# A change to a kernel

A Trainium2 kernel in raw Bass. Each change is traced through the code before it is run; then its result is given, and at the end why.

## The reference

~~~python
import numpy as np
import jax
import jax.numpy as jnp
def _softmax(x, axis=-1):
    return jax.nn.softmax(x, axis=axis)
def _gelu(x):
    return jax.nn.gelu(x, approximate=True)
def _silu(x):
    return jax.nn.silu(x)
def _sigmoid(x):
    return jax.nn.sigmoid(x)
def _layernorm(x, axis=-1, eps=1e-05):
    m = jnp.mean(x, axis=axis, keepdims=True)
    v = jnp.var(x, axis=axis, keepdims=True)
    return (x - m) / jnp.sqrt(v + eps)
def _scatter_add(tgt, idx, src, axis=0):
    return tgt.at[idx].add(src)
def _segment_sum(src, seg, n):
    return jax.ops.segment_sum(src, seg, n)
kernel_name = 'mk_seq_postln_d1_jaxref_r8_235fc1'
def setup_inputs(seed: int=0):
    np.random.seed(seed)
    _w = jnp.asarray
    def _L0_attn_setup():
        import jax, jax.numpy as jnp
        import numpy as np
        B, N, D, H = (4, 256, 128, 8)
        HD = D // H
        TEMPER = 1.0
        LN_EPS = 1e-05
        def _leaky(x):
            return jnp.where(x > 0, x, 0.01 * x)
        key = jax.random.key(seed)
        ks = jax.random.split(key, 6)
        return {'h': jax.random.normal(ks[0], (B, N, D), dtype=jnp.float32), 'Wl': jax.random.normal(ks[1], (D, D), dtype=jnp.float32) * D ** (-0.5), 'Wr': jax.random.normal(ks[2], (D, D), dtype=jnp.float32) * D ** (-0.5), 'att_l': jax.random.normal(ks[3], (1, HD), dtype=jnp.float32) * HD ** (-0.5), 'att_r': jax.random.normal(ks[4], (1, HD), dtype=jnp.float32) * HD ** (-0.5), 'Wf': jax.random.normal(ks[5], (D, D), dtype=jnp.float32) * D ** (-0.5), 'ln_gamma': jnp.ones((D,), dtype=jnp.float32), 'ln_beta': jnp.zeros((D,), dtype=jnp.float32)}
    _L0_attn_in = _L0_attn_setup()
    def _L0_ffn_setup():
        import jax, jax.numpy as jnp
        import numpy as np
        D_MODEL = 128
        D_HIDDEN = 512
        NUM_BANKS = 16
        NUM_SELECTED = 2
        key = jax.random.key(seed)
        ks = jax.random.split(key, 7)
        s = 0.02
        return {'tensor': jax.random.normal(ks[0], (4, 128, D_MODEL), dtype=jnp.float32), 'Wr': jax.random.normal(ks[1], (D_MODEL, NUM_BANKS), dtype=jnp.float32) * s, 'br': jnp.zeros((NUM_BANKS,), dtype=jnp.float32), 'W1': jax.random.normal(ks[2], (NUM_BANKS, D_MODEL, D_HIDDEN), dtype=jnp.float32) * s, 'b1': jnp.zeros((NUM_BANKS, D_HIDDEN), dtype=jnp.float32), 'W2': jax.random.normal(ks[3], (NUM_BANKS, D_HIDDEN, D_MODEL), dtype=jnp.float32) * s, 'b2': jnp.zeros((NUM_BANKS, D_MODEL), dtype=jnp.float32)}
    _L0_ffn_in = _L0_ffn_setup()
    _d = {'L0_attn_h': _L0_attn_in['h'], 'L0_attn_Wl': _L0_attn_in['Wl'], 'L0_attn_Wr': _L0_attn_in['Wr'], 'L0_attn_att_l': _L0_attn_in['att_l'], 'L0_attn_att_r': _L0_attn_in['att_r'], 'L0_attn_Wf': _L0_attn_in['Wf'], 'L0_attn_ln_gamma': _L0_attn_in['ln_gamma'], 'L0_attn_ln_beta': _L0_attn_in['ln_beta'], 'L0_ffn_Wr': _L0_ffn_in['Wr'], 'L0_ffn_br': _L0_ffn_in['br'], 'L0_ffn_W1': _L0_ffn_in['W1'], 'L0_ffn_b1': _L0_ffn_in['b1'], 'L0_ffn_W2': _L0_ffn_in['W2'], 'L0_ffn_b2': _L0_ffn_in['b2']}
    _x0 = _d['L0_attn_h']
    _d['L0_attn_h'] = jax.random.normal(jax.random.fold_in(jax.random.key(seed), 1), (8, 256, 128), dtype=_x0.dtype)
    del _x0
    return _d
def reference(L0_attn_h, L0_attn_Wl, L0_attn_Wr, L0_attn_att_l, L0_attn_att_r, L0_attn_Wf, L0_attn_ln_gamma, L0_attn_ln_beta, L0_ffn_Wr, L0_ffn_br, L0_ffn_W1, L0_ffn_b1, L0_ffn_W2, L0_ffn_b2):
    def _L0_attn_ref(h, Wl, Wr, att_l, att_r, Wf, ln_gamma, ln_beta):
        import jax, jax.numpy as jnp
        import numpy as np
        B, N, D, H = (4, 256, 128, 8)
        HD = D // H
        TEMPER = 1.0
        LN_EPS = 1e-05
        def _leaky(x):
            return jnp.where(x > 0, x, 0.01 * x)
        b, n, d = h.shape
        fl = (h @ Wl.T).reshape(b, n, H, HD).transpose(0, 2, 1, 3)
        fr = (h @ Wr.T).reshape(b, n, H, HD).transpose(0, 2, 1, 3)
        sl = jnp.einsum('bhnd,d->bhn', _leaky(fl), att_l[0])
        sr = jnp.einsum('bhnd,d->bhn', _leaky(fr), att_r[0])
        score = (sl[:, :, :, None] + sr[:, :, None, :]) / TEMPER
        p = jax.nn.softmax(score, axis=-1)
        ctx = jnp.einsum('bhnm,bhmd->bhnd', p, fr)
        h_sa = ctx.transpose(0, 2, 1, 3).reshape(b, n, d)
        fh = h_sa @ Wf.T
        y = h + fh
        mu = jnp.mean(y, axis=-1, keepdims=True)
        var = jnp.mean(jnp.square(y - mu), axis=-1, keepdims=True)
        return (y - mu) * jax.lax.rsqrt(var + LN_EPS) * ln_gamma + ln_beta
    def _L0_ffn_ref(tensor, Wr, br, W1, b1, W2, b2):
        import jax, jax.numpy as jnp
        import numpy as np
        D_MODEL = 128
        D_HIDDEN = 512
        NUM_BANKS = 16
        NUM_SELECTED = 2
        logits = jnp.einsum('bsd,de->bse', tensor, Wr) + br
        probs = jax.nn.softmax(logits, axis=-1)
        topv, topi = jax.lax.top_k(probs, NUM_SELECTED)
        gate = jnp.sum(jax.nn.one_hot(topi, NUM_BANKS, dtype=tensor.dtype) * topv[..., None], axis=-2)
        h = jax.nn.relu(jnp.einsum('bsd,edh->bseh', tensor, W1) + b1)
        y = jnp.einsum('bseh,ehm->bsem', h, W2) + b2
        out = jnp.einsum('bse,bsem->bsm', gate, y)
        return out
    x = L0_attn_h
    x = _layernorm(x + _L0_attn_ref(x, L0_attn_Wl, L0_attn_Wr, L0_attn_att_l, L0_attn_att_r, L0_attn_Wf, L0_attn_ln_gamma, L0_attn_ln_beta), axis=-1)
    x = _layernorm(x + _L0_ffn_ref(x, L0_ffn_Wr, L0_ffn_br, L0_ffn_W1, L0_ffn_b1, L0_ffn_W2, L0_ffn_b2), axis=-1)
    return x
_drawn_inputs = setup_inputs
def setup_inputs(seed=0):
    import zlib
    import numpy as np
    out = dict(_drawn_inputs(seed))
    spreads = {'L0_attn_ln_gamma': (1.0, 0.2),
     'L0_attn_ln_beta': (0.0, 0.1),
     'L0_ffn_br': (0.0, 0.619),
     'L0_ffn_b1': (0.0, 0.8),
     'L0_ffn_b2': (0.0, 0.625)}
    factors = {'L0_attn_Wl': 8.0,
     'L0_attn_att_l': 8.0,
     'L0_ffn_Wr': 3.81,
     'L0_ffn_W1': 7.143,
     'L0_ffn_W2': 5.526}
    for name, (base, spread) in spreads.items():
        noise = np.random.default_rng([zlib.crc32(name.encode()), seed]).standard_normal(out[name].shape)
        drawn = base * np.exp(spread * noise) if base else spread * noise
        out[name] = jnp.asarray(drawn.astype(out[name].dtype))
    for name, factor in factors.items():
        out[name] = (out[name] * factor).astype(out[name].dtype)
    return out
~~~

## The kernel

This version passes the check below. Parts that the changes do not touch are left out, as marked.

~~~python
import numpy as np
import concourse.bass as bass
from concourse import mybir
from contextlib import ExitStack
P = 128
B, N, D = 8, 256, 128
H, HD = 8, 16
E, F = 16, 512
TOK = B * N
NT = TOK // P
NCH = 4
TC = NT // NCH
CW = TC * P
FC = F // P
K2 = 2
# ... lines 16 to 24 stand in the diff
          ("turn", 12.46), ("mix", 15.87), ("norm1", 19.86), ("norm2", 22.79), ("turn_x1", 24.56),
          ("logits", 28.31), ("rank", 28.74), ("dispatch0", 31.76), ("dispatch1", 33.76), ("dispatch2", 35.76),
          ("dispatch3", 37.76))
STARTS = (0, 6.12, 14.12, 22.12)
ORDER = [(j, name) for _, j, name in sorted((STARTS[j] + at, j, name) for name, at in STAGES for j in range(NCH))]
def columns(widths):
    at, out = 0, {}
    for name, w in widths:
        out[name] = (at, at + w)
        at += w
    return out, at
# ... lines 36 to 43 stand in the diff
    def put(name, a):
        where, (lo, hi) = (c0, CCOLS0[name]) if name in CCOLS0 else (c, CCOLS[name])
        where[:, lo:hi] = a
    p = np.arange(P)[:, None]
    e = np.arange(E)
    put("same_head", p // HD == np.arange(D)[None] // HD)
    put("head_of", p // HD == np.arange(H)[None])
    put("head_first", p == HD * np.arange(H)[None])
    put("ident", p == np.arange(P)[None])
    put("before", p < np.arange(P)[None])
# ... lines 54 to 66 stand in the diff
    f32, bf16, f16 = mybir.dt.float32, mybir.dt.bfloat16, mybir.dt.float16
    i32, u32 = mybir.dt.int32, mybir.dt.uint32
    ALU, ACT, AX = mybir.AluOpType, mybir.ActivationFunctionType, mybir.AxisListType.X
    ctx = ExitStack()
    with ctx:
        def sb(name, shape, dt=f32):
            return ctx.enter_context(nc.sbuf_tensor(name, shape, dt))
        def sem(name):
            return ctx.enter_context(nc.semaphore(name))
        par0, par, con0, con = sb("par0", [P, PW0]), sb("par", [P, PW]), sb("con0", [P, CWID0]), sb("con", [P, CWID])
        views = {}
        for t, cols in ((par0, PCOLS0), (par, PCOLS), (con0, CCOLS0), (con, CCOLS)):
            for name, (lo, hi) in cols.items():
                views[name] = t[:, lo:hi]
        h_sb = sb("h_sb", [P, NT, D])
        ht_sb = sb("ht_sb", [D, TOK])
# ... lines 83 to 87 left out
        ones_bf = sb("ones_bf", [P, P], bf16)
# ... lines 89 to 91 left out
        h_beta = sb("h_beta", [P, NT, D])
        gates = sb("gates", [P, 2, NT, E])
# ... lines 94 to 119 left out
        x1_rows = sb("x1_rows", [P, NT, W])
        x1t = sb("x1t", [D, 2, CW])
        lg = sb("lg", [P, NT, E])
        top = sb("top", [P, NT, 8])
        topi = sb("topi", [P, NT, 8], u32)
        pick = sb("pick", [P, NT, K2, E])
        both = sb("both", [P, NT, E], bf16)
        exin = sb("exin", [P, NT, E + 1])
        exo = sb("exo", [P, NT, E + 1])
        esum = sb("esum", [P, NT])
        g12 = sb("g12", [P, NT, K2])
# ... lines 131 to 138 stand in the diff
        endt = sb("endt", [P, E])
# ... lines 140 to 147 stand in the diff
        bank = sb("bank", [1, Q + DEPTH], i32)
        dst = sb("dst", [P, Q], i32)
        xg = sb("xg", [P, DEPTH, W])
# ... lines 151 to 158 stand in the diff
        x1 = x1_rows[:, :, 0:D]
        ya, yb, res = h_sb, ht_sb[:, :].rearrange("p (t d) -> p t d", d=D), h_beta
        bk = [ctx.enter_context(nc.psum_tensor(f"bank{i}", [P, 512], f32)) for i in range(8)]
        ps_fr, ps_fl, ps_sr, ps_row, ps_g, ps_mix, ps_rt = bk[0:2], bk[2], bk[3], bk[4], bk[5], bk[6], bk[7]
        ps_sl, ps_stat = ps_row[:, 0:32], ps_row[:, 32:64]
        ps_lg, ps_rank, ps_count = ps_rt[:, 0:64], ps_rt[:, 128:208], ps_rt[:, 192:208]
        ps_tiles, ps_byq, ps_gt, ps_bias = bk[3], bk[2], bk[1], bk[2:4]
        ps_h, ps_x, ps_y = (bk[0:2], bk[2:4]), (bk[4], bk[7]), bk[5:7]
        par0_in, par_in, con0_in, con_in = sem("par0_in"), sem("par_in"), sem("con0_in"), sem("con_in")
        h_in = [sem(f"h_in{j}") for j in range(NCH)]
        ht_in = [sem(f"ht_in{j}") for j in range(NCH)]
# ... lines 170 to 177 stand in the diff
        sr_ready, negmax_ready, col_ready, csumd_ready = (
            sem("sr_ready"), sem("negmax_ready"), sem("col_ready"), sem("csumd_ready"))
        sl_ready, g_ready, g_copied = sem("sl_ready"), sem("g_ready"), sem("g_copied")
        d1_ready, row_ready = sem("d1_ready"), sem("row_ready")
        scale_ready, scale_t_ready, scale_t_copied = sem("scale_ready"), sem("scale_t_ready"), sem("scale_t_copied")
        fh_ready, y_ready = sem("fh_ready"), sem("y_ready")
        mv_ready = [sem(f"mv_ready{n}") for n in range(3)]
        rstd_ready = [sem(f"rstd_ready{n}") for n in range(3)]
        centred, x1_low, x1_high = sem("centred"), sem("x1_low"), sem("x1_high")
        x1t_ready, x1t_copied = sem("x1t_ready"), sem("x1t_copied")
# ... lines 188 to 195 stand in the diff
            sem("gates_ready"), sem("gates_turned"), sem("gates_t_ready"), sem("bias_ready"), sem("base_ready"))
        x_in = [sem(f"x_in{k}") for k in range(DEPTH)]
        scattered = [sem(f"scattered{k}") for k in range(DEPTH)]
        xt_done, xt_copied, dst_ready = sem("xt_done"), sem("xt_copied"), sem("dst_ready")
        w1_ready, up_low, up_high = sem("w1_ready"), sem("up_low"), sem("up_high")
        relu_dve, relu_act = sem("relu_dve"), sem("relu_act")
        down_done, yo_ready = sem("down_done"), sem("yo_ready")
        ya_in = [sem(f"ya_in{j}") for j in range(NCH)]
        yb_in = [sem(f"yb_in{j}") for j in range(NCH)]
        y1_scaled, y2_added, y1_added, res_ready, last_halves, out_done = (
            sem("y1_scaled"), sem("y2_added"), sem("y1_added"), sem("res_ready"), sem("last_halves"), sem("out_done"))
# ... lines 207 to 209 left out
        yb_v = y_rows[0:TOK, :].rearrange("(b p u) d -> p b (u d)", p=P, u=2)
        ya_v = y_rows[TOK:2 * TOK, :].rearrange("(b p u) d -> p b (u d)", p=P, u=2)
# ... lines 212 to 217 left out
        def loop(engine, step):
            full = Q // DEPTH
            for k in range(DEPTH):
                step(k, k, 0)
            with engine.Fori(1, full) as i:
                for k in range(DEPTH):
                    step(DEPTH * i + k, k, i)
            for q in range(DEPTH * full, Q):
                step(q, q % DEPTH, full)
# ... lines 227 to 233 left out
        def _(sp):
            sp.dma_start(par0[:, :], first_params[:, :]).then_inc(par0_in, 16)
            for j in range(NCH):
                sp.dma_start(ht_sb[:, j * CW:(j + 1) * CW], h_t[:, j * CW:(j + 1) * CW]).then_inc(ht_in[j], 16)
            for j in range(NCH):
                sp.dma_start(by_batch(h_sb, j), h_v[:, 2 * j:2 * j + 2, :]).then_inc(h_in[j], 16)
            for e in range(0, E, 4):
                sp.dma_start(w1_sb[:, e * F:(e + 4) * F], w1[:, e * F:(e + 4) * F]).then_inc(w_in, 16)
                sp.dma_start(w2_sb[:, e * F:(e + 4) * F], w2[:, e * F:(e + 4) * F]).then_inc(w_in, 16)
            sp.dma_start(b1_sb[:, :], b1[:, :]).then_inc(b_in, 16)
            sp.wait_ge(b2_cleared, 1)
# ... lines 245 to 260 stand in the diff
                sp.dma_start(xg[:, k, :], x_rows[bass.ds(at, P), :]).then_inc(x_in[k], 16)
            loop(sp, fetch)
            for k in range(DEPTH):
                sp.wait_ge(scattered[k], 16 * len(range(k, Q, DEPTH)))
            for j in range(NCH):
                sp.dma_start(by_batch(ya, j), ya_v[:, 2 * j:2 * j + 2, :]).then_inc(ya_in[j], 16)
                sp.dma_start(by_batch(yb, j), yb_v[:, 2 * j:2 * j + 2, :]).then_inc(yb_in[j], 16)
            for j in range(NCH):
                sp.wait_ge(res_ready, j + 1)
                if j >= NCH - 2:
                    sp.wait_ge(last_halves, j - NCH + 3)
                sp.dma_start(out_v[:, 2 * j:2 * j + 2, :], by_batch(res, j)).then_inc(out_done, 16)
            sp.wait_ge(out_done, 16 * NCH)
        @block.scalar
        def _(act):
# ... lines 276 to 289 left out
            def factors(j):
# ... lines 291 to 294 left out
                for b in range(2):
                    nc.scalar.activation(col[:, s, b * N:(b + 1) * N], ps_sr[:, b * N:(b + 1) * N], ACT.Exp,
                                         bias=stat[:, j, b:b + 1],
                                         accum_out=stat[:, j, 2 + b:3 + b]).then_inc(col_ready, 1)
# ... lines 299 to 319 left out
            def turn_x1(j):
                act.wait_ge(x1t_ready, j + 1)
                nc.scalar.activation(x1t[:, j % 2, :], ps_rt[:, :], ACT.Copy).then_inc(x1t_copied, 1)
            def rank(j):
                act.wait_ge(exin_ready, j + 1)
# ... lines 325 to 335 stand in the diff
                e = act.snap(held[k % 2], min_val=0, max_val=E - 1)
                nc.scalar.activation(w1_now[:, k % 2, :], w1_sb[:, bass.ds(e * F, F)], ACT.Copy).then_inc(w1_ready, 1)
            def relu_high(q, k):
                act.wait_ge(up_high, q + 1)
                if not known(q) or q >= 2:
                    act.wait_ge(down_done, q - 1)
                for c in range(FC // 2, FC):
                    ins = nc.scalar.activation(hid[:, k % 2, c, :],
                                               ps_h[k % 2][1][:, (c % 2) * P:(c % 2 + 1) * P], ACT.Relu,
                                               bias=by_q[:, c, bass.ds(q, 1)])
# ... lines 346 to 350 left out
            def step(q, k, i):
                if not known(q) or q + 1 < Q:
# ... lines 353 to 365 left out
        def _(pool):
            links = [0]
            def link(ins):
                links[0] += 1
                ins.then_inc(pool_link, 1)
                pool.wait_ge(pool_link, links[0])
# ... lines 372 to 381 stand in the diff
                if n == 0:
                    nc.gpsimd.tensor_tensor(rstd[:, n, j, :], ve[:, n, j, :], views["minus_half"],
                                            ALU.pow).then_inc(rstd_ready[n], 1)
                    return
                link(nc.gpsimd.tensor_tensor(rstd[:, n, j, :], ve[:, n, j, :], views["minus_half"], ALU.pow))
                nc.gpsimd.tensor_tensor(shift[:, n, j, :], negmean[:, n, j, :], rstd[:, n, j, :],
                                        ALU.mult).then_inc(rstd_ready[n], 1)
            def project(j):
                s = j % 2
                pool.wait_ge(pos_l_ready, j + 1)
                nc.gpsimd.tensor_tensor(leaky_l[:, s, :], leaky_l[:, s, :], neg_l[:, s, :],
                                        ALU.subtract).then_inc(leaky_l_ready, 1)
# ... lines 394 to 397 left out
                nc.gpsimd.tensor_tensor(h_beta[:, tiles(j), :], h_sb[:, tiles(j), :],
                                        views["beta"].unsqueeze(1).to_broadcast([P, TC, D]),
                                        ALU.add).then_inc(hbeta_ready, 1)
# ... lines 401 to 404 left out
            def dispatch(t):
                def scatter(j):
                    if t == 0:
                        pool.wait_ge(x1_low, j + 1)
# ... lines 409 to 414 stand in the diff
                                                     bass.IndirectOffsetOnAxis(ap=slot[:, k:k + 1], axis=0),
                                                     x1_rows[:, TC * j + t, :], None).then_inc(dispatched, 16)
                return scatter
            in_order(project=project, mix=mix, norm1=norm1, dispatch0=dispatch(0), dispatch1=dispatch(1),
                     dispatch2=dispatch(2), dispatch3=dispatch(3))
            for q in range(Q):
                pool.wait_ge(yo_ready, q + 1)
                nc.gpsimd.indirect_dma_start(y_rows[:, :], bass.IndirectOffsetOnAxis(ap=dst[:, q:q + 1], axis=0),
                                             yo[:, q % DEPTH, :], None).then_inc(scattered[q % DEPTH], 16)
            def add_y1(j):
                pool.wait_ge(y1_scaled, j + 1)
                pool.wait_ge(y2_added, j + 1)
                nc.gpsimd.tensor_tensor(ya[:, tiles(j), :], ya[:, tiles(j), :], yb[:, tiles(j), :],
                                        ALU.add).then_inc(y1_added, 1)
# ... lines 429 to 435 left out
        def _(dve):
            links = [0]
            def link(ins):
                links[0] += 1
                ins.then_inc(dve_link, 1)
                dve.wait_ge(dve_link, links[0])
            dve.wait_ge(par0_in, 16)
            dve.wait_ge(con0_in, 16)
            nc.vector.tensor_scalar(att_r_blk[:, :], views["same_head"], views["att_r"], None, ALU.mult)
            nc.vector.tensor_scalar(att_l_blk[:, :], views["head_of"], views["att_l"], None,
                                    ALU.mult).then_inc(blocks_ready, 1)
            def project(j):
# ... lines 448 to 451 left out
                if j == 0:
                    dve.wait_ge(con_in, 16)
                    nc.vector.tensor_copy(before_bf[:, :], views["before"]).then_inc(before_ready, 1)
# ... lines 455 to 458 left out
            def factors(j):
                s = j % 2
                for b in range(2):
                    dve.wait_ge(col_ready, 2 * j + b + 1)
                    ins = nc.vector.scalar_tensor_tensor(junk[:, b, :], col[:, s, b * N:(b + 1) * N], 1.0,
                                                         ps_fr[s][:, b * N:(b + 1) * N], ALU.mult, ALU.mult,
                                                         accum_out=csum[:, j, b:b + 1])
                link(ins)
                if j >= 2:
                    dve.wait_ge(g_ready, j - 1)
                nc.vector.tensor_tensor(csumd[:, s, :, :], views["head_of"].unsqueeze(1).to_broadcast([D, 2, H]),
                                        csum[:, j, :].unsqueeze(2).to_broadcast([D, 2, H]), ALU.mult)
                nc.vector.tensor_tensor(statd[:, s, :, :], views["head_first"].unsqueeze(1).to_broadcast([D, 4, H]),
                                        stat[:, j, :].unsqueeze(2).to_broadcast([D, 4, H]),
                                        ALU.mult).then_inc(csumd_ready, 1)
# ... lines 474 to 477 left out
            def weigh(j):
# ... lines 479 to 484 left out
                nc.vector.tensor_tensor(quad(d1[:, :]), quad(d0[:, :]), negr, ALU.subtract).then_inc(d1_ready, 1)
            def scales(j):
# ... lines 487 to 491 left out
                nc.vector.tensor_tensor(scale[:, s, :, :].rearrange("p t h -> p (t h)"), row[:, :], rden[:, :],
                                        ALU.mult).then_inc(scale_ready, 1)
            def moments(n, x, j):
# ... lines 495 to 500 left out
                if n:
                    nc.vector.tensor_scalar(negmean[:, n, j, :], mv[:, n, j, :, 0], -1.0, None, ALU.mult)
                nc.vector.tensor_scalar(ve[:, n, j, :], mv[:, n, j, :, 1], LN_EPS, None,
                                        ALU.add).then_inc(mv_ready[n], 1)
            def mix(j):
                dve.wait_ge(h_in[j], 16)
                dve.wait_ge(fh_ready, j + 1)
                nc.vector.tensor_tensor(x1[:, tiles(j), :], by_tile(ps_mix), h_sb[:, tiles(j), :],
                                        ALU.add).then_inc(y_ready, 1)
# ... lines 510 to 513 left out
                for t in range(TC):
                    ins = nc.vector.scalar_tensor_tensor(x1[:, TC * j + t, :], x1[:, TC * j + t, :],
                                                         mv[:, 0, j, t, 0:1], views["gamma"], ALU.subtract, ALU.mult)
                ins.then_inc(centred, 1)
            def norm1(j):
# ... lines 519 to 521 left out
                for t in range(TC):
                    ins = nc.vector.scalar_tensor_tensor(x1[:, TC * j + t, :], x1[:, TC * j + t, :],
                                                         rstd[:, 0, j, t:t + 1], h_beta[:, TC * j + t, :],
                                                         ALU.mult, ALU.add)
                link(ins)
                moments(1, x1, j)
            def norm2(j):
                dve.wait_ge(rstd_ready[1], j + 1)
                for t in range(TC // 2):
                    ins = nc.vector.tensor_scalar(x1[:, TC * j + t, :], x1[:, TC * j + t, :], mv[:, 1, j, t, 0:1],
                                                  rstd[:, 1, j, t:t + 1], ALU.subtract, ALU.mult)
                ins.then_inc(x1_low, 1)
            def logits(j):
                T = tiles(j)
                dve.wait_ge(lg_ready, j + 1)
                link(nc.vector.tensor_tensor(lg[:, T, :], ps_lg.rearrange("p (t e) -> p t e", t=TC),
                                             views["gate_b"].unsqueeze(1).to_broadcast([P, TC, E]), ALU.add))
                for t in range(TC * j, TC * (j + 1)):
                    ins = nc.vector.max(top[:, t, :], lg[:, t, :])
                link(ins)
                for t in range(TC * j, TC * (j + 1)):
                    ins = nc.vector.max_index(topi[:, t, :], top[:, t, :], lg[:, t, :])
                link(ins)
                link(nc.vector.tensor_tensor(
                    pick[:, T, :, :], views["iota_e"].unsqueeze(1).unsqueeze(1).to_broadcast([P, TC, K2, E]),
                    topi[:, T, 0:K2].unsqueeze(3).to_broadcast([P, TC, K2, E]), ALU.is_equal))
                nc.vector.tensor_tensor(both[:, T, :], pick[:, T, 0, :], pick[:, T, 1, :],
                                        ALU.add).then_inc(both_ready, 1)
                nc.vector.tensor_tensor(exin[:, T, 0:E], lg[:, T, :], top[:, T, 0:1].to_broadcast([P, TC, E]),
                                        ALU.subtract)
                nc.vector.tensor_tensor(exin[:, T, E:E + 1], top[:, T, 1:2], top[:, T, 0:1],
                                        ALU.subtract).then_inc(exin_ready, 1)
                nc.vector.tensor_copy(x1_rows[:, T, D + 1:D + 2], topi[:, T, 0:1])
            def rank(j):
                T = tiles(j)
                T2 = slice(TC * K2 * j, TC * K2 * (j + 1))
                dve.wait_ge(rank_ready, j + 1)
                nc.vector.tensor_tensor(
                    rsel[:, :, :, :], pick[:, T, :, :],
                    ps_rank[:, 0:TC * E].rearrange("p (t e) -> p t e", t=TC).unsqueeze(2)
                    .to_broadcast([P, TC, K2, E]), ALU.mult).then_inc(rank_read, 1)
                dve.wait_ge(rank_read, j + 1)
                ranks = rankf[:, j % 2, :]
                link(nc.vector.tensor_reduce(ranks, rsel[:, :, :, :].rearrange("p t k e -> p (t k) e"), AX, ALU.add))
                nc.vector.scalar_tensor_tensor(slot[:, T2].rearrange("p (t k) -> p t k", k=K2), topi[:, T, 0:K2],
# ... lines 567 to 574 stand in the diff
                link(nc.vector.tensor_reduce(esum[:, T], exo[:, T, 0:E], AX, ALU.add))
                link(nc.vector.reciprocal(g12[:, T, 0], esum[:, T]))
                link(nc.vector.tensor_tensor(g12[:, T, 1], exo[:, T, E], g12[:, T, 0], ALU.mult))
            in_order(project=project, scores=scores, factors=factors, weigh=weigh, scales=scales, mix=mix, norm1=norm1,
                     norm2=norm2, logits=logits, rank=rank)
            link(nc.vector.tensor_reduce(ntl[:, :], by_bank(cmp), AX, ALU.add))
# ... lines 581 to 600 stand in the diff
            link(nc.vector.tensor_tensor(gates[:, 0, :, :], pick[:, :, 0, :],
                                         g12[:, :, 0:1].to_broadcast([P, NT, E]), ALU.mult))
            link(nc.vector.tensor_tensor(gates[:, 1, :, :], pick[:, :, 1, :],
                                         g12[:, :, 1:2].to_broadcast([P, NT, E]), ALU.mult))
            nc.vector.tensor_tensor(gates[:, 0, :, :], gates[:, 0, :, :], gates[:, 1, :, :],
                                    ALU.add).then_inc(gates_ready, 1)
# ... lines 607 to 612 left out
            def relu_low(q, k, c):
                if c == 0:
                    dve.wait_ge(up_low, q + 1)
                nc.vector.tensor_scalar(hid[:, k % 2, c, :], ps_h[k % 2][0][:, c * P:(c + 1) * P],
                                        by_q[:, c, bass.ds(q, 1)], 0.0, ALU.add, ALU.max).then_inc(relu_dve, 1)
            def copy_y(q, k, i):
                dve.wait_ge(down_done, q + 1)
                if not known(q) or q >= DEPTH:
                    dve.wait_ge(scattered[k], 16 * i)
                nc.vector.tensor_copy(yo[:, k, :], ps_y[k % 2][:, 0:D]).then_inc(yo_ready, 1)
# ... lines 623 to 639 stand in the diff
            relu_low(0, 0, 0)
# ... lines 641 to 646 stand in the diff
                    copy_xt(q + 2, k + 2)
                more = not known(q) or q + 1 < Q
                n = 2 if not known(q) or q + 2 < Q else 1
                if k % 2:
                    index_parts(q + 1, (k + 1) % DEPTH, n)
                if more:
                    relu_low(q + 1, k + 1, 0)
                if k % 2:
                    index_rows(q + 1, (k + 1) % DEPTH, n)
# ... lines 656 to 663 stand in the diff
                nc.vector.tensor_tensor(base[:, tiles(j), :], by_tile(ps_bias[j % 2]), x1[:, tiles(j), :],
                                        ALU.add).then_inc(base_ready, 1)
            def add_y2(j):
                dve.wait_ge(yb_in[j], 16)
                for t in range(TC * j, TC * (j + 1)):
                    ins = nc.vector.scalar_tensor_tensor(yb[:, t, :], yb[:, t, :], g12[:, t, 1:2], base[:, t, :],
                                                         ALU.mult, ALU.add)
# ... lines 671 to 681 left out
            for j in range(NCH - 2, NCH):
                dve.wait_ge(rstd_ready[2], j + 1)
                for t in range(TC // 2):
                    ins = nc.vector.tensor_scalar(res[:, TC * j + t, :], ya[:, TC * j + t, :], mv[:, 2, j, t, 0:1],
                                                  rstd[:, 2, j, t:t + 1], ALU.subtract, ALU.mult)
                ins.then_inc(last_halves, 1)
        @block.tensor
        def _(pe):
            ident = views["ident"]
            def project(j):
# ... lines 692 to 698 left out
                nc.tensor.matmul(ps_fr[s][:, :], views["wr_t"], rows, start=True, stop=True).then_inc(fr_ready, 1)
                if j:
                    pe.wait_ge(pos_l_ready, j)
                nc.tensor.matmul(ps_fl[:, :], views["wl_t"], rows, start=True, stop=True).then_inc(fl_ready, 1)
# ... lines 703 to 710 left out
            def weigh(j):
# ... lines 712 to 725 left out
                for b in range(2):
                    ins = nc.tensor.matmul(ps_g[0:H, b * D:(b + 1) * D], csumd[:, s, b, :], views["wf_t"],
                                           start=True, stop=True)
                ins.then_inc(g_ready, 1)
            def turn(j):
# ... lines 731 to 736 left out
                for t in range(TC):
                    ins = nc.tensor.transpose(ps_mix[0:H, t * P:(t + 1) * P], scale[:, s, t, :], ident)
# ... lines 739 to 747 left out
            def turn_x1(j):
# ... lines 749 to 752 left out
                for t in range(TC):
                    ins = nc.tensor.transpose(ps_rt[:, t * P:(t + 1) * P], x1[:, TC * j + t, :], ident)
                ins.then_inc(x1t_ready, 1)
            def logits(j):
                pe.wait_ge(x1t_copied, j + 1)
                for t in range(TC):
                    ins = nc.tensor.matmul(ps_lg[:, E * t:E * (t + 1)], x1t[:, j % 2, t * P:(t + 1) * P],
                                           views["gate_w"], start=True, stop=True)
                ins.then_inc(lg_ready, 1)
            def rank(j):
# ... lines 763 to 773 stand in the diff
                ins.then_inc(rank_ready, 1)
            in_order(project=project, scores=scores, weigh=weigh, turn=turn, mix=mix, turn_x1=turn_x1, logits=logits,
                     rank=rank)
            pe.wait_ge(row_bank_ready, 1)
# ... lines 778 to 784 stand in the diff
            for c in range(FC + 1):
                which = b1_sb[:, c * P:(c + 1) * P] if c < FC else views["bank_no"][0:E, :]
                ins = nc.tensor.matmul(ps_byq[:, c * Q:(c + 1) * Q], which, bank_hot[:, :], start=True, stop=True)
            ins.then_inc(by_q_summed, 1)
            pe.wait_ge(gates_ready, 1)
            for j in range(NCH):
                ins = nc.tensor.transpose(ps_gt[0:TC * E, j * P:(j + 1) * P],
                                          gates[:, 0, tiles(j), :].rearrange("p t e -> p (t e)"), ident)
            ins.then_inc(gates_turned, 1)
            held = [pe.alloc_register(f"pe_bank{k}") for k in range(2)]
            def turn_x(q, k, i):
                pe.wait_ge(x_in[k % DEPTH], 16 * (i + 1))
                nc.tensor.transpose(ps_x[k % 2][:, 0:P], xg[:, k % DEPTH, 0:D], ident).then_inc(xt_done, 1)
            def up(q, k):
                pe.wait_ge(xt_copied, q + 1)
                pe.wait_ge(w1_ready, q + 1)
                for c in range(FC):
# ... lines 802 to 807 left out
            def down(q, k):
                e = pe.snap(held[k % 2], min_val=0, max_val=E - 1)
                pe.wait_ge(relu_dve, 2 * (q + 1))
                for c in range(FC):
                    if c == FC // 2:
                        pe.wait_ge(relu_act, q + 1)
                    ins = nc.tensor.matmul(ps_y[k % 2][:, 0:D], hid[:, k % 2, c, :],
                                           w2_sb[:, bass.ds(e * F + c * P, P)], start=c == 0, stop=c == FC - 1)
# ... lines 816 to 821 left out
            def step(q, k, i):
                if not known(q) or q + 2 < Q:
                    turn_x(q + 2, k + 2, i + (k + 2) // DEPTH)
                if not known(q) or q + 1 < Q:
                    up(q + 1, k + 1)
                pe.reg_load(held[k % 2], bank[0:1, bass.ds(q, 1)])
# ... lines 828 to 835 left out
def kernel(L0_attn_h, L0_attn_Wl, L0_attn_Wr, L0_attn_att_l, L0_attn_att_r, L0_attn_Wf, L0_attn_ln_gamma,
# ... lines 837 to 839 left out
    a = [np.asarray(x) for x in (L0_attn_h, L0_attn_Wl, L0_attn_Wr, L0_attn_att_l, L0_attn_att_r, L0_attn_Wf,
# ... lines 841 to 843 left out
    def rows(v):
        return np.broadcast_to(v.reshape(1, -1), (P, v.size))
    c0, c = shape_constants()
    ins = {
        "h": h,
        "h_t": h.reshape(B, P, 2, D).transpose(3, 0, 2, 1).reshape(D, TOK),
        "first_params": np.concatenate([wr.T, wl.T, np.tile(att_r.reshape(-1), H)[:, None],
                                        np.tile(att_l.reshape(-1), H)[:, None]], axis=1),
# ... lines 852 to 859 left out
    ins = {k: np.ascontiguousarray(v) for k, v in ins.items()}
# ... lines 861 to 863 left out
    x_rows = nc.dram_tensor("x_rows", (XROWS, W), mybir.dt.float32, kind="Internal").ap()
# ... lines 865 to 868 left out
~~~

## The check

Each version is built for the chip and then run in the instruction-level simulator with its race detector on. The run must end, and the outputs must be finite and agree with the reference within bounds. A version can fail by a data race, a semaphore race, a deadlock, NaN or inf, wrong values, a read of memory that it has not written, or a refusal by the build. The simulator fills memory that was never written with NaN and refuses most reads of bytes that still belong to an earlier tile.

## Change 1, to the kernel above

~~~diff
--- before.py
+++ after.py
@@ -16,9 +16,8 @@
 Q = (TOK * K2 + E * (P - 1)) // P
 LN_EPS = 1e-5
 REGION = TOK + P
-REG_T = REGION // P
-XROWS = E * REGION + P
-W = D + 3
+XROWS = E * REGION
+W = D + 2
 DEPTH = 4
 YROWS = K2 * TOK + Q * P
 STAGES = (("project", 0), ("scores", 5.82), ("factors", 5.92), ("weigh", 8.96), ("scales", 10.96),
@@ -36,8 +35,8 @@
 PCOLS0, PW0 = columns([("wr_t", D), ("wl_t", D), ("att_r", 1), ("att_l", 1)])
 PCOLS, PW = columns([("wf_t", D), ("gamma", D), ("beta", D), ("gate_w", E), ("gate_b", E)])
 CCOLS0, CWID0 = columns([("same_head", D), ("head_of", H), ("head_first", H)])
-CCOLS, CWID = columns([("ident", P), ("before", P), ("token", NT), ("iota_e", E), ("bank_no", P), ("dump", Q), ("pad_row", 3),
-                       ("region", E), ("bank_before", E * E), ("tile_floor", E * E), ("tile", 1), ("start", E),
+CCOLS, CWID = columns([("ident", P), ("before", P), ("token", NT), ("iota_e", E), ("bank_no", P), ("dump", Q),
+                       ("region", E), ("bank_before", E * E), ("tile_floor", E * E), ("tile", 1), ("upturned", 1),
                        ("minus_half", TC)])
 def shape_constants():
     c0, c = np.zeros((P, CWID0), np.float32), np.zeros((P, CWID), np.float32)
@@ -54,13 +53,12 @@
     put("token", N * (np.arange(NT)[None] // 2) + 2 * p + np.arange(NT)[None] % 2)
     put("iota_e", e[None])
     put("bank_no", p)
-    put("dump", P * np.arange(Q)[None])
-    put("pad_row", np.concatenate([K2 * TOK + p, np.full_like(p, -1), np.ones_like(p)], axis=1))
-    put("region", REGION * e[None])
+    put("dump", K2 * TOK + P * np.arange(Q)[None] + p)
+    put("upturned", 2 * P - 1 - p)
+    put("region", REGION * e[None] - P)
     put("bank_before", (e[None, :] < e[:, None]).reshape(1, -1))
-    put("tile_floor", np.broadcast_to(P * e[None, :], (E, E)).reshape(1, -1))
+    put("tile_floor", np.broadcast_to(P * e[None, :] + P, (E, E)).reshape(1, -1))
     put("tile", p)
-    put("start", REG_T * e[None] + p - E * REG_T)
     put("minus_half", -0.5)
     return c0, c
 def routed_block(nc, h, h_t, first_params, params, first_consts, consts, w1, w2, b1, b2, out, x_rows, y_rows):
@@ -131,8 +129,8 @@
         rsel = sb("rsel", [P, TC, K2, E])
         rankf = sb("rankf", [P, 2, TC * K2])
         slot = sb("slot", [P, NT * K2], i32)
-        pads_at = sb("pads_at", [1, E], i32)
         pad_rows = sb("pad_rows", [P, W])
+        row_end = sb("row_end", [P, E])
         ntl = sb("ntl", [P, E])
         cmp = sb("cmp", [P, E * E])
         off = sb("off", [P, E])
@@ -140,8 +138,11 @@
         past = sb("past", [P, E])
         within = sb("within", [P, E])
         start = sb("start_", [P, E])
-        junk_e = sb("junk_e", [P, 2, E])
-        row_bank = sb("row_bank", [P, 2])
+        junk_e = sb("junk_e", [P, 3, E])
+        left = sb("left", [P, E])
+        row_bank = sb("row_bank", [P, 3])
+        filled = sb("filled", [P, Q])
+        dump_at = sb("dump_at", [P, Q])
         bank_hot = sb("bank_hot", [E, Q])
         by_q = sb("by_q", [P, FC + 1, Q])
         tile_row = sb("tile_row", [1, Q], i32)
@@ -151,8 +152,9 @@
         xt = sb("xt", [D, 2, P])
         yo = sb("yo", [P, DEPTH, D])
         first = sb("first", [P, 2])
-        dump = sb("dump_", [P, 2])
         row_no = sb("row_no", [P, 2])
+        row_in = sb("row_in", [P, 2])
+        tags = xg[:, :, D:W]
         w1_now = leaky_r
         hid = leaky_l[:, :, :].rearrange("p k (c t) -> p k c t", c=FC)
         base = h_beta
@@ -170,8 +172,8 @@
         w_in, b_in, b2_cleared = sem("w_in"), sem("b_in"), sem("b2_cleared")
         ones_ready, blocks_ready, before_ready = sem("ones_ready"), sem("blocks_ready"), sem("before_ready")
         hbeta_ready, tags_ready = sem("hbeta_ready"), sem("tags_ready")
-        dve_link, pool_link, parts_link, row_no_link = (
-            sem("dve_link"), sem("pool_link"), sem("parts_link"), sem("row_no_link"))
+        dve_link, pool_link, parts_link, row_no_link, row_in_link = (
+            sem("dve_link"), sem("pool_link"), sem("parts_link"), sem("row_no_link"), sem("row_in_link"))
         fr_ready, fl_ready = sem("fr_ready"), sem("fl_ready")
         low_r_ready, pos_l_ready = sem("low_r_ready"), sem("pos_l_ready")
         leaky_r_ready, leaky_l_ready = sem("leaky_r_ready"), sem("leaky_l_ready")
@@ -188,8 +190,8 @@
         lg_ready, both_ready, rank_ready, rank_read = (
             sem("lg_ready"), sem("both_ready"), sem("rank_ready"), sem("rank_read"))
         exin_ready, exo_ready = sem("exin_ready"), sem("exo_ready")
-        slot_ready, dispatched, pads_at_ready, pads_ready, pads_out = (
-            sem("slot_ready"), sem("dispatched"), sem("pads_at_ready"), sem("pads_ready"), sem("pads_out"))
+        slot_ready, dispatched, pads_ready, pads_out = (
+            sem("slot_ready"), sem("dispatched"), sem("pads_ready"), sem("pads_out"))
         row_bank_ready, tiles_turned, tiles_ready = sem("row_bank_ready"), sem("tiles_turned"), sem("tiles_ready")
         bank_hot_ready, by_q_summed, by_q_ready = sem("bank_hot_ready"), sem("by_q_summed"), sem("by_q_ready")
         gates_ready, gates_turned, gates_t_ready, bias_ready, base_ready = (
@@ -245,16 +247,12 @@
             for t in range(TC):
                 sp.dma_start(b2_sb[E * t:E * (t + 1), t, :], b2[:, :]).then_inc(b_in, 16)
             sp.wait_ge(pads_ready, 1)
-            sp.dma_start(x_rows[E * REGION:E * REGION + P, :], pad_rows[:, :]).then_inc(pads_out, 16)
-            sp.wait_ge(pads_at_ready, 1)
-            for e in range(0, E, 2):
-                at = sp.value_load(pads_at[0:1, e:e + 1], min_val=e * REGION, max_val=e * REGION + TOK)
-                sp.dma_start(x_rows[bass.ds(at, P), :], pad_rows[:, :]).then_inc(pads_out, 16)
+            sp.dma_start(x_rows.rearrange("(e r) w -> r e w", r=REGION)[0:P, :, :],
+                         pad_rows[:, :].unsqueeze(1).to_broadcast([P, E, W])).then_inc(pads_out, 16)
             sp.wait_ge(tiles_ready, 1)
             sp.wait_ge(dispatched, 16 * NT * K2)
-            sp.wait_ge(pads_out, 16 * (E + 1))
             def fetch(q, k, i):
-                at = sp.value_load(tile_row[0:1, bass.ds(q, 1)], min_val=0, max_val=E * REGION)
+                at = sp.value_load(tile_row[0:1, bass.ds(q, 1)], min_val=0, max_val=E * REGION - P)
                 if not known(q) or q >= DEPTH:
                     sp.wait_ge(xt_done, q - DEPTH + 1)
                     sp.wait_ge(dst_ready, q - DEPTH + 1)
@@ -325,11 +323,6 @@
                 nc.scalar.activation(exo[:, tiles(j), :], exin[:, tiles(j), :], ACT.Exp).then_inc(exo_ready, 1)
             in_order(project=project, factors=factors, weigh=weigh, scales=scales, turn=turn, norm2=norm2,
                      turn_x1=turn_x1, rank=rank)
-            act.wait_ge(pads_ready, 1)
-            act.wait_ge(pads_at_ready, 1)
-            for e in range(1, E, 2):
-                at = act.value_load(pads_at[0:1, e:e + 1], min_val=e * REGION, max_val=e * REGION + TOK)
-                act.dma_start(x_rows[bass.ds(at, P), :], pad_rows[:, :]).then_inc(pads_out, 16)
             held = [act.alloc_register(f"act_bank{k}") for k in range(2)]
             def load_w1(q, k):
                 act.reg_load(held[k % 2], bank[0:1, bass.ds(q, 1)])
@@ -372,10 +365,8 @@
             nc.gpsimd.memset(ones[:, :], 1.0)
             nc.gpsimd.memset(ones_bf[:, :], 1.0).then_inc(ones_ready, 1)
             nc.gpsimd.memset(b2_sb[:, :, :], 0.0).then_inc(b2_cleared, 1)
-            nc.gpsimd.memset(pad_rows[:, 0:D], 0.0)
-            nc.gpsimd.memset(x1_rows[:, :, D + 2:D + 3], 0.0)
+            nc.gpsimd.memset(pad_rows[:, :], 0.0).then_inc(pads_ready, 1)
             pool.wait_ge(con_in, 16)
-            nc.gpsimd.tensor_copy(pad_rows[:, D:W], views["pad_row"]).then_inc(pads_ready, 1)
             nc.gpsimd.tensor_copy(x1_rows[:, :, D:D + 1], views["token"].unsqueeze(2)).then_inc(tags_ready, 1)
             def rsqrt(n, j):
                 pool.wait_ge(mv_ready[n], j + 1)
@@ -409,6 +400,8 @@
                         pool.wait_ge(x1_high, j + 1)
                         pool.wait_ge(tags_ready, 1)
                         pool.wait_ge(slot_ready, j + 1)
+                        if j == 0:
+                            pool.wait_ge(pads_out, 16)
                     for c in range(K2):
                         k = K2 * (TC * j + t) + c
                         nc.gpsimd.indirect_dma_start(x_rows[:, :],
@@ -567,8 +560,7 @@
                                                float(REGION), ranks.rearrange("p (t k) -> p t k", k=K2),
                                                ALU.mult, ALU.add).then_inc(slot_ready, 1)
                 if j == NCH - 1:
-                    nc.vector.tensor_tensor(pads_at[:, :], ps_count[0:1, :], views["region"][0:1, :],
-                                            ALU.add).then_inc(pads_at_ready, 1)
+                    nc.vector.tensor_tensor(row_end[:, :], ps_count, views["region"], ALU.add)
                     link(nc.vector.tensor_tensor(by_bank(cmp), by_bank(views["tile_floor"]),
                                                  ps_count.unsqueeze(2).to_broadcast([P, E, E]), ALU.is_lt))
                 dve.wait_ge(exo_ready, j + 1)
@@ -581,20 +573,27 @@
             link(nc.vector.tensor_tensor(by_bank(cmp), by_bank(views["bank_before"]),
                                          ntl[:, :].unsqueeze(1).to_broadcast([P, E, E]), ALU.mult))
             link(nc.vector.tensor_reduce(off[:, :], by_bank(cmp), AX, ALU.add))
-            nc.vector.tensor_scalar(start[:, :], off[:, :], -1.0, None, ALU.mult)
+            nc.vector.tensor_scalar(left[:, :], off[:, :], views["tile"], float(P), ALU.subtract, ALU.mult)
             link(nc.vector.tensor_tensor(endt[:, :], off[:, :], ntl[:, :], ALU.add))
-            nc.vector.tensor_tensor(start[:, :], start[:, :], views["start"], ALU.add)
+            nc.vector.tensor_tensor(left[:, :], left[:, :], ps_count, ALU.add)
             link(nc.vector.tensor_scalar(past[:, :], endt[:, :], views["tile"], None, ALU.is_le))
+            nc.vector.scalar_tensor_tensor(start[:, :], left[:, :], 2.0 * P, left[:, :], ALU.min, ALU.subtract)
             link(nc.vector.scalar_tensor_tensor(within[:, :], off[:, :], views["tile"], past[:, :], ALU.is_le,
                                                 ALU.subtract))
+            link(nc.vector.tensor_tensor(start[:, :], start[:, :], row_end[:, :], ALU.add))
+            nc.vector.scalar_tensor_tensor(junk_e[:, 2, :], left[:, :], 2.0 * P, within[:, :], ALU.min, ALU.mult,
+                                           accum_out=row_bank[:, 2:3])
             nc.vector.scalar_tensor_tensor(junk_e[:, 0, :], start[:, :], 1.0, within[:, :], ALU.mult, ALU.mult,
                                            accum_out=row_bank[:, 0:1])
             nc.vector.scalar_tensor_tensor(junk_e[:, 1, :], views["iota_e"], 1.0, within[:, :], ALU.mult, ALU.mult,
                                            accum_out=row_bank[:, 1:2]).then_inc(row_bank_ready, 1)
             dve.wait_ge(tiles_turned, 1)
-            nc.vector.tensor_scalar(tile_row[:, :], ps_tiles[0:1, 0:Q], float(E * REG_T), float(P), ALU.add, ALU.mult)
+            nc.vector.tensor_copy(tile_row[:, :], ps_tiles[0:1, 0:Q])
             nc.vector.tensor_copy(bank[:, 0:Q], ps_tiles[0:1, Q:2 * Q]).then_inc(tiles_ready, 1)
             nc.vector.tensor_copy(bank_hot[:, :], ps_tiles[0:E, 2 * Q:3 * Q]).then_inc(bank_hot_ready, 1)
+            link(nc.vector.tensor_scalar(filled[:, :], ps_tiles[:, 3 * Q + P:4 * Q + P], views["upturned"], None, ALU.is_gt))
+            link(nc.vector.tensor_tensor(dump_at[:, :], filled[:, :], views["dump"], ALU.mult))
+            nc.vector.tensor_tensor(dump_at[:, :], views["dump"], dump_at[:, :], ALU.subtract)
             dve.wait_ge(by_q_summed, 1)
             nc.vector.tensor_copy(by_q[:, :, :].rearrange("p c q -> p (c q)"),
                                   ps_byq[:, 0:(FC + 1) * Q]).then_inc(by_q_ready, 1)
@@ -623,17 +622,19 @@
             def index_parts(q, k, n=2):
                 if not known(q) or q:
                     dve.wait_ge(dst_ready, q)
-                tag = xg[:, k:k + n, :]
-                nc.vector.tensor_tensor(first[:, 0:n], tag[:, :, D + 1], by_q[:, FC, bass.ds(q, n)], ALU.is_equal)
-                nc.vector.tensor_tensor(dump[:, 0:n], tag[:, :, D + 2], views["dump"][:, bass.ds(q, n)],
-                                        ALU.mult).then_inc(parts_link, n)
+                nc.vector.tensor_tensor(first[:, 0:n], tags[:, k:k + n, 1], by_q[:, FC, bass.ds(q, n)],
+                                        ALU.is_equal).then_inc(parts_link, n)
             def index_rows(q, k, n=2):
                 dve.wait_ge(parts_link, q + n)
-                nc.vector.scalar_tensor_tensor(row_no[:, 0:n], first[:, 0:n], float(TOK), xg[:, k:k + n, D],
+                nc.vector.scalar_tensor_tensor(row_no[:, 0:n], first[:, 0:n], float(TOK), tags[:, k:k + n, 0],
                                                ALU.mult, ALU.add).then_inc(row_no_link, n)
+            def index_in(q, k, n=2):
+                dve.wait_ge(row_no_link, q + n)
+                nc.vector.tensor_tensor(row_in[:, 0:n], row_no[:, 0:n], filled[:, bass.ds(q, n)],
+                                        ALU.mult).then_inc(row_in_link, n)
             def index(q, k, n=2):
-                dve.wait_ge(row_no_link, q + n)
-                nc.vector.tensor_tensor(dst[:, bass.ds(q, n)], row_no[:, 0:n], dump[:, 0:n],
+                dve.wait_ge(row_in_link, q + n)
+                nc.vector.tensor_tensor(dst[:, bass.ds(q, n)], row_in[:, 0:n], dump_at[:, bass.ds(q, n)],
                                         ALU.add).then_inc(dst_ready, n)
             copy_xt(0, 0)
             copy_xt(1, 1)
@@ -641,6 +642,7 @@
             relu_low(0, 0, 1)
             index_parts(0, 0)
             index_rows(0, 0)
+            index_in(0, 0)
             index(0, 0)
             def step(q, k, i):
                 if not known(q) or q + 2 < Q:
@@ -656,8 +658,10 @@
                 if more:
                     relu_low(q + 1, k + 1, 1)
                 if k % 2:
+                    index_in(q + 1, (k + 1) % DEPTH, n)
+                copy_y(q, k, i)
+                if k % 2:
                     index(q + 1, (k + 1) % DEPTH, n)
-                copy_y(q, k, i)
             loop(dve, step)
             for j in range(NCH):
                 dve.wait_ge(bias_ready, j + 1)
@@ -763,11 +767,13 @@
                 if j == 0:
                     pe.wait_ge(before_ready, 1)
                 pe.wait_ge(both_ready, j + 1)
+                nc.tensor.matmul(ps_rank[:, 0:E * (TC + 1)], ones_bf[:, :], ones_bf[:, 0:E * (TC + 1)], start=True,
+                                 stop=False, skip_group_check=True)
                 for t in range(TC * (j + 1)):
                     lo = max(t - TC * j + 1, 0)
                     nc.tensor.matmul(ps_rank[:, E * lo:E * (TC + 1)], ones_bf[:, :],
                                      both[:, t, :].unsqueeze(1).to_broadcast([P, TC + 1 - lo, E]),
-                                     start=t == 0, stop=False, skip_group_check=True)
+                                     start=False, stop=False, skip_group_check=True)
                 for t in range(TC):
                     ins = nc.tensor.matmul(ps_rank[:, E * t:E * (t + 1)], before_bf[:, :], both[:, TC * j + t, :],
                                            start=False, stop=t == TC - 1, skip_group_check=True)
@@ -778,7 +784,9 @@
             for c in range(2):
                 ins = nc.tensor.matmul(ps_tiles[0:1, c * Q:(c + 1) * Q], row_bank[:, c:c + 1], ident[:, 0:Q],
                                        start=True, stop=True)
-            ins = nc.tensor.transpose(ps_tiles[0:E, 2 * Q:2 * Q + P], within[:, :], ident)
+            nc.tensor.transpose(ps_tiles[0:E, 2 * Q:2 * Q + P], within[:, :], ident)
+            ins = nc.tensor.matmul(ps_tiles[:, 3 * Q + P:4 * Q + P], row_bank[:, 2:3].to_broadcast([P, P]),
+                                   ident[:, 0:Q], start=True, stop=True)
             ins.then_inc(tiles_turned, 1)
             pe.wait_ge(b_in, 16 * (1 + TC))
             pe.wait_ge(bank_hot_ready, 1)
~~~

### Trace

1. Hunks in order.
- Constants: `XROWS = E * REGION`, `W = D + 2`. With TOK=2048, `REGION` = 2176, XROWS = 34816, Q = 6128//128 = 47.
- Consts: `pad_row` and `start` leave, `upturned` arrives, and `dump`, `region`, `tile_floor` change.
- SBUF: `pads_at` and `dump_` leave; `row_end`, `left`, `filled`, `dump_at`, `row_in` and the view `tags` arrive; `junk_e` and `row_bank` get a third column.
- Semaphores: `row_in_link` in, `pads_at_ready` out.
- SP: one pad DMA replaces 17 split over SP and ACT; the `pads_out` wait leaves SP. ACT loses its pad loop.
- Pool: `pads_ready` moves to the memset; scatter 0 waits `pads_out`.
- DVE: tile starts recomputed; `filled` and `dump_at` built; `index_in` added; `copy_y` now precedes `index`.
- PE: a ones matmul opens the rank group in bank 7; a fourth product goes into bank 3.

2. Rank values. The first matmul, `ones_bf` against `ones_bf[:, 0:80]`, puts 128 in all 80 columns with start=True. Later ones use start=False, so they add: every column's written bit was just set. For j=0, t=0, lo=1, columns 16:80 gain tile 0; t=3 gives lo=4, columns 64:80. For j=3, t runs 0..15 and t=15 gives lo=4. So `ps_rank` is 128 + rank, and `ps_count` (ps_rt 192:208, rank columns 64:80) is 128 + count. Clearing the bits of bank 7 harms no open group; `ps_lg` keeps its data, and was read before `both_ready`, which PE awaits.

3. Slots. topi*2176 + 128 + rank spans offsets 128..2175 in a region; the largest is 15*2176+2175 = 34815, the last row of XROWS. In bounds.

4. Tile count. `tile_floor` is P*e+P, compared `is_lt` with count+128, hence P*e < count: the old ceiling. Sixteen floors cover count 2048.

5. Tile start. `left` = (off - tile)*128 + count + 128. With local tile t and remainder r = count - 128t, left = r + 128. `row_end` = REGION*e + count. `start` = min(left,256) - left + row_end.
For r ≥ 128 this is REGION*e + 128 + 128t. For r < 128 it is REGION*e + count, the 128 rows ending at the last token. With count=200: t=0 reads 128..255; t=1 has r=72, reads 200..327, of which 256..327 are new. With count=5: rows 5..132, of which 5..127 are pads. The greatest start is 15*2176+2048 = 34688 = `E * REGION - P`, exactly the max_val.

6. Are the repeated rows written twice? `filled` is min(left,256) > 255 - p, so p ≥ 128 - r; r=72 gives p ≥ 56, and 200+56 = 256, the first new row. A full tile gives 256 > 255-p for every p. An unused tile has `within` zero, so row_bank is 0,0,0: start 0, bank 0, nothing filled. It fetches region 0's pads, zeros.
`dst` is row_no for filled rows, else 4096+128q+p. The largest is 4096+5888+127 = 10111, below YROWS 10112. Destinations are unique in a DMA, which the Trainium skill's DMA page demands of indirect scatter.

7. Which bytes are read unwritten? Pads are rows 0..127 of each region. The destination `"(e r) w -> r e w"` sliced 0:P is [128,16,130]; the source is `pad_rows` with a zero step in dim 1, a source repeat, legal. The memset now covers all 130 columns. A short tile reads only pads and dispatched tokens. Column D of `x1_rows` comes from the token copy, D+1 from topi0; D+2 exists nowhere.

8. Does a fetch race the pad DMA, now SP does not await it? Pool waits `pads_out` 16 in `if t == 0`, j == 0, ahead of the first scatter; a single DMA gives 16. SP then waits `dispatched`, 16*32, so the order is transitive. Any cycle? SP reaches the pad DMA after `b2_cleared` and `pads_ready`, both raised by Pool before its first wait.

9. The DVE chain. `left` is covered by the `endt` link before its in-place add; that add is covered by the `past` link; `start` min/subtract by the `within` link; the next `start` add is itself linked. `row_end` is covered by the linked `cmp`. All three accumulations read settled operands; `within` is linked.
`filled` and `dump_at` product are linked. The final subtract has no link of its own, but the later linked gate products follow it on the FIFO engine before any `index`.

10. Bank 7. The late read `left + ps_count` lies after the rank phase. `ps_x[1]` is bk[7], written by turn_x(1). PE first waits `row_bank_ready`, raised after that read and its link. No collision. Each new tensor_tensor has just one PSUM input.

11. Bank 3. New columns 3Q+P..4Q+P are 269..316; the transpose occupies 94..222. In one bank, disjoint. The stationary `row_bank[:, 2:3].to_broadcast([P, P])` has step 0 along columns; times `ident[:, 0:Q]` it gives row_bank[q,2] on every partition, sum over p with one nonzero. Values up to 34688 are exact in fp32.
Is the read of `filled` late? `bank_hot_ready` precedes it, and PE then writes bk[2]. Bank 3 is next written by up(1), behind `pe.wait_ge(gates_ready, 1)`, which DVE raises after the linked `filled`. Closed.

12. Index pipeline. Trip q=0: each link goes to 2, `index` sets dst_ready 2. At step q=1: index_parts(2) waits dst_ready 2; parts_link, row_no_link and row_in_link reach 4. Middle, q=21, k=1: base 22, slots 2,3, all to 24. Last, q=45: base 46, n=1, since 47<47 is false; total 47. `row_in` reuse is covered by the dst_ready wait at the next index_parts.

13. Does `copy_y` before `index` starve anyone? At odd q, copy_y(q) waits down(q); PE first does turn_x(q+2), whose fetch needs dst_ready q-1. The previous index pair left dst_ready at q+1. No cycle. Pool reads dst[q+1] only behind yo_ready q+2, from copy_y(q+1), which follows index(q+1) on DVE's strict FIFO. For dst[q], index ran two steps earlier.

14. ACT lost only waits tied to its pad DMAs; where it awaits `bank` is in lines left out, and the removed waits did not cover `bank`. SBUF growth is a few hundred bytes per partition.

15. Nothing found fails. The riskiest new access is the DVE read of bank 3 for `filled`, after `bank_hot_ready`; `pe.wait_ge(gates_ready, 1)` closes it. Next is the unwaited pad region, closed by Pool's `pads_out` wait. Residual doubt rests on the builder accepting the zero-step stationary operand and the three-dim pad DMA. The forecast is a pass.

Verdict before the run: it passes the check (chance of passing: 86 in 100).

### Result

The version passed the check. It also gave the right result on a Trainium2 chip.

## Why change 1 passed

A near version produced NaN or inf:

~~~text
NonfiniteError: x_rows has 7800 nan elements, 46.875%
~~~

From that version to this one:

~~~diff
--- before.py
+++ after.py
@@ -56,5 +56,5 @@
     put("dump", K2 * TOK + P * np.arange(Q)[None] + p)
     put("upturned", 2 * P - 1 - p)
-    put("region", REGION * e[None])
+    put("region", REGION * e[None] - P)
     put("bank_before", (e[None, :] < e[:, None]).reshape(1, -1))
     put("tile_floor", np.broadcast_to(P * e[None, :] + P, (E, E)).reshape(1, -1))
~~~

The fragile point is an offset held twice. The opening matmul `ones_bf[:, 0:E * (TC + 1)]` adds 128 to every rank and count, so tokens fill offsets 128 to 127+count of a region while `ps_count` is 128+count. `put("region", REGION * e[None] - P)` takes the 128 out again in `row_end`. A last tile with r < 128 then starts at REGION*e + count, and its 128 rows end on the last token, with pads or earlier tokens before it.

The near version keeps `REGION * e[None]`, so every used tile starts 128 rows late. A tile with r < 256 then runs past the last token into rows that neither the pad DMA (offsets 0 to 127) nor a scatter wrote. The message fits: 7800 / 130 = 60 rows, and 60/128 = 46.875%. A tile with 128 ≤ r < 256 would start at 256+128t and end at 383+128t, leaving 256 - r unwritten rows. Sixty of them means r = 196. That the SP fetch of such a tile is the read refused is likely, since the message names only `x_rows`. The offset rule comes from the code; the message shows the unwritten rows.

The trace in hindsight. Step 5 decided it: it derives `row_end` = REGION*e + count and places the short tile on written rows; step 7 names who wrote them.

Step 10, "Each new tensor_tensor has just one PSUM input", is false: only the `row_end` and `left` additions read `ps_count`; those into `start`, `dump_at` and `row_in` read none. The limit of one still holds.

Step 11, "are 269..316" and "the transpose occupies 94..222", are each one too far: with Q = 47 the columns are 269..315 and 94..221, still disjoint.

Step 14 leans on left-out ACT lines. The pass settles that the build takes the zero-step stationary operand and the pad DMA, and the chip run gave the right result with both.

To carry over. When a constant is added to counts or ranks that serve as row addresses, recompute each start derived from them, for a full and a short last tile, and check that every fetched row lies among the pad or scattered rows.
